# A change to a kernel

A Trainium2 kernel in raw Bass. Each change is traced through the code before it is run; then its result is given, and at the end why.

## The inputs

From the reference program:

~~~python
kernel_name = 'mk_early_fusion_d2_tok_img768_r4_3fa488'
~~~

The reference program's inputs, by name, type and shape:

~~~text
x: float32 [16, 1, 224, 224]
txt: float32 [16, 128, 192]
L0_tok_W: float32 [192, 256]
L0_attn_W_A: float32 [192, 12]
L0_attn_W_V: float32 [192, 192]
L0_attn_W_proj: float32 [192, 192]
L0_attn_b_proj: float32 [192]
L0_ffn_in_weight: float32 [768, 192]
L0_ffn_in_bias: float32 [768]
L0_ffn_out_weight: float32 [768, 192]
L1_attn_sc_token: float32 [1, 196, 192]
L1_attn_W_qkv: float32 [192, 576]
L1_attn_W_proj: float32 [192, 192]
L1_attn_b_proj: float32 [192]
L1_ffn_w_router: float32 [4, 192]
L1_ffn_gamma1: float32 [192]
L1_ffn_beta1: float32 [192]
L1_ffn_w1: float32 [1344, 192]
L1_ffn_b1: float32 [1344]
L1_ffn_w2: float32 [384, 960]
L1_ffn_b2: float32 [384]
~~~

## The kernel

This version passes the check below. Parts that the changes do not touch are left out, as marked.

~~~python
import numpy as np
import concourse.bass as bass
from concourse import mybir
from contextlib import ExitStack
B = 16
IMG, TXT, SC = 196, 128, 196
N = IMG + TXT
# ... lines 8 to 13 stand in the diff
TK2, KT2 = P, T
FH = 768
FT = FH // 128
E, CAP = 4, N // 2
# ... lines 18 to 20 left out
FW = 82
SCALE = float(D) ** -0.5
Q_PARTS = (0, 0, 0, 1, 1, 2)
K_PARTS = (0, 1, 2, 0, 1, 0)
GROUPS = 3
class Ring:
    def __init__(self, name, banks, fillings, signal, first):
        self.banks, self.uses, self.start, self.size = banks, [], {}, {}
        for step, uses in fillings:
            self.start[step], self.size[step] = len(self.uses), len(uses)
            self.uses += uses
        self.full = signal(name + "_full", len(self.uses), first=first)
        self.free = {e: signal(f"{name}_free_{e}", self.uses.count(e), first=first) for e in sorted(set(self.uses))}
    def skip(self, eng, who, i, step):
        if step not in self.start:
            return
        u, n = self.start[step], self.size[step]
        if who == "pe":
# ... lines 39 to 43 left out
            eng.wait_ge(self.full.sem, self.full.at(i, u))
            eng.sem_inc(self.full.sem, n)
        elif self.uses[u:u + n].count(who):
            s = self.free[who]
            eng.wait_ge(s.sem, s.at(i, self.uses[:u].count(who)))
            eng.sem_inc(s.sem, self.uses[u:u + n].count(who))
    def order(self, u):
        return self.uses[:u + 1].count(self.uses[u])
    def filled(self, eng, i, u):
        eng.wait_ge(self.full.sem, self.full.at(i, u + 1))
# ... lines 54 to 65 left out
    def at(self, u):
        return self.banks[:, u % 2, :]
class Signal:
    def __init__(self, sem, per, primed=1, first=0):
        self.sem, self.per, self.primed, self.first = sem, per, primed, first
    def at(self, i, n):
        return (i + self.primed) * self.per + n
def build(nc, A):
    fp32, bf16, i32 = mybir.dt.float32, mybir.dt.bfloat16, mybir.dt.int32
    ALU, ACT, AX = mybir.AluOpType, mybir.ActivationFunctionType, mybir.AxisListType
    ctx = ExitStack()
    with ctx:
        def sb(name, shape, dt=fp32):
            return ctx.enter_context(nc.sbuf_tensor(name, shape, dt))
        primed = []
        def signal(name, per=1, prime=1, first=0):
            s = Signal(ctx.enter_context(nc.semaphore(name)), per, prime - first, first)
            if per and prime:
# ... lines 84 to 115 stand in the diff
        h = sb("h", [P, T, C])
        xn = sb("xn", [P, T, C])
        st = sb("st", [P, T, 6])
        mv = sb("mv", [P, T, 2])
# ... lines 120 to 144 stand in the diff
        mp = sb("mp", [P, T, 3, 4], bf16)
        mT = sb("mT", [12, N], bf16)
        NP = 12
        prob = sb("prob", [128, NP, N])
        av = sb("av", [128, GROUPS, N])
# ... lines 150 to 155 left out
        lg = sb("lg", [P, T, E])
        lmx = sb("lmx", [P, T])
        nta = sb("nta", [P, T])
# ... lines 159 to 173 stand in the diff
        fin = sb("fin", [P, T, C])
        lin = ctx.enter_context(nc.psum_tensor("lin", [128, 2, 512], fp32))
        mps = ctx.enter_context(nc.psum_tensor("mps", [128, 2, 512], fp32))
        sps = ctx.enter_context(nc.psum_tensor("sps", [128, 3, 512], fp32))
        aps = ctx.enter_context(nc.psum_tensor("aps", [128, 512], fp32))
        def dram(name, shape, dt=fp32):
# ... lines 180 to 186 stand in the diff
        TAIL = {0: ["den"], 1: ["norm"], 3: ["proj4"], 4: ["t4"], 5: ["log"], 6: ["exp", "ln5"], 7: ["prob"],
                8: ["prt", "t5"]}
        LATE = {0: ["hidden"], 1: ["out"], 2: ["t3"], 5: ["qk"], "end": ["values"]}
        EARLY = {3: ["tok"], 6: ["t1"], 7: ["zv"], 8: ["zt"], 9: ["dft"], 12: ["inv"], 13: ["proj"], "end": ["t2"]}
        TAIL2 = {0: ["den"], 1: ["norm", "gate"], 2: ["final"]}
        MOE = {0: ["count"], 1: ["qk"], 4: ["hidden"], "end": ["values"]}
        OUT = {3: ["out"]}
        d, a = ["dve"], ["act"]
        BANKS = {"tok": a, "t1": a * 2, "zv": d + a * 2, "zt": d, "dft": d * 2, "inv": a * 2, "proj": d * 2, "t2": a * 2,
                 "hidden": a * 6, "out": d * 2, "t3": a * 2, "qk": d * 4, "values": a * 2,
                 "den": d, "norm": d * GROUPS, "proj4": d * 2, "t4": a * 2, "log": d, "prt": d, "t5": a * 2,
                 "gate": a * 2, "final": d * 2, "count": d * 2}
        def fillings(slots, streams, att=None):
# ... lines 200 to 209 left out
        class Attention:
# ... lines 211 to 228 left out
            def maxima(self, slot):
# ... lines 230 to 235 left out
                size = self.mu // parts
# ... lines 237 to 243 left out
        one = Attention("own_shared", KT1, TK1, 2, v1, [TAIL], -2)
        two = Attention("own", KT2, TK2, 1, v2, [TAIL2], -1)
        back, last = one.ring, two.ring
        front = Ring("front", lin, fillings(one.slots, [LATE, EARLY]), signal, -2)
        moe = Ring("moe", lin, fillings(two.slots, [OUT, MOE]), signal, -1)
        F, R, M, O = front.start, back.start, moe.start, last.start
# ... lines 250 to 283 left out
        loads, setup_dve, setup_pe, setup_act, setup_pool, sc_first, sc_rest, sc_mid, sc_pieces, sc_scr, sc_pack = (
# ... lines 285 to 295 left out
        of_ready = signal("of_ready")
# ... lines 297 to 304 left out
        moe_in = signal("moe_in", 32)
        tail_in = signal("tail_in", 32)
        yT_ready = signal("yT_ready", 2)
        fin_ready = signal("fin_ready")
# ... lines 309 to 314 stand in the diff
            (w_in, A["w_in"]), (b_in, A["b_in"]), (w_out, A["w_out"]), (w_qkv, A["w_qkv"]),
            (w_r, A["w_r"]), (gamma, A["gamma"]), (beta, A["beta"]), (w_1, A["w_1"]),
            (w_2, A["w_2"]), (ident, A["ident"]), (dft, A["dft"]), (idft, A["idft"]),
            (spread, A["spread"]), (gather, A["gather"]), (emask, A["emask2"]), (emaskc, A["emask"])]
        NLOAD = len(LOADS) + 3 * H + 3 + 1
        def tiles2(bank):
            return bank.rearrange("p (t c) -> p t c", t=2)[:, :, 0:C]
        @block.sync
        def _(sp):
            for s in primed:
                sp.sem_inc(s.sem, s.at(s.first, 0))
            for dst, src in LOADS:
                sp.dma_start(dst.ap(), src).then_inc(loads.sem, 16)
            sp.wait_ge(setup_pool.sem, 2)
            for hd in range(H):
                r = 32 * (hd % 4)
                sp.dma_start(w_p1[r:r + D, hd // 4, :], A["w_p1"][hd * D:(hd + 1) * D, :]).then_inc(loads.sem, 16)
                for s in range(2):
                    sp.dma_start(w_2a[r:r + D, s, hd // 4, :],
                                 A["w_2a"][s, hd * D:(hd + 1) * D, :]).then_inc(loads.sem, 16)
# ... lines 335 to 341 stand in the diff
                             piece[:, 2 + m, :, 0:SC]).then_inc(sc_scr.sem, 16)
            sp.wait_ge(sc_scr.sem, 32)
            for r, s in enumerate(K_PARTS):
                sp.dma_start(kpack[r * D:(r + 1) * D, :, N:NK1],
                             scr[1, s, :, 0:SC].rearrange("(h d) n -> d h n", d=D)).then_inc(sc_pack.sem, 16)
# ... lines 347 to 363 left out
            def max_rows(att, i, slot):
                q = att.maxima(slot)[0]
                if att.batch(i, q) is None:
                    return
                att.ring.emptied(sp, i, att.ring.start["row", slot])
                for s in range(3):
                    sp.dma_start(qpack[6 * D + s:6 * D + s + 1, 4 * q:4 * q + 4, :],
                                 mT[4 * s:4 * s + 4, :]).then_inc(att.rows_in.sem, 16)
            def first_loop(i):
# ... lines 373 to 379 left out
                if has(i, 1, B):
                    back.emptied(sp, i, R["prt"])
                    sp.sem_inc(gate_sp.sem)
                    sp.dma_start(pr_d[bass.ds(j * E, E), :], prT[:, :]).then_inc(spilled.sem, 16)
                    back.emptied(sp, i, R["t5"] + 1)
                    sp.dma_start(y_d[j], yA[:, :, :]).then_inc(spilled.sem, 16)
# ... lines 386 to 396 left out
            sp.dma_start(sel_d.rearrange("b e n -> (b e) n"), selall[:, :]).then_inc(picks_out.sem, 16)
            sp.dma_start(gate_d.rearrange("b e n -> (b e) n"), gateall[:, :]).then_inc(picks_out.sem, 16)
            sp.wait_ge(picks_out.sem, 32)
            def second_loop(i):
# ... lines 401 to 414 stand in the diff
                if has(i, -1, B - 2):
                    pack(two, i + 1, 0)
                    pack(two, i + 1, 1)
                max_rows(two, i, 3 * KT2 - 2)
                if has(i, -1, B - 2):
                    pack(two, i + 1, 2)
            loops(sp, second_loop, True)
# ... lines 422 to 437 stand in the diff
                pool.wait_ge(sc_mid.sem, m - 1)
                nc.gpsimd.tensor_tensor(piece[:, m, 2, 0:SC], rest[:, m, 0:SC], piece[:, m, 1, 0:SC],
                                        ALU.subtract).then_inc(sc_pieces.sem, 1)
            pool.wait_ge(loads.sem, 16 * NLOAD)
            def load_x(j):
                front.filled(pool, j - 3, F["tok"])
                front.emptied(pool, j - 3, F["proj"] + 1)
                pool.dma_start(pT[:, :, :], A["x"][j]).then_inc(x_in.sem, 16)
                pool.dma_start(hin[IMG - P:P, 1, :], A["txt"][j, 0:2 * P - IMG, :]).then_inc(x_in.sem, 16)
                pool.dma_start(hin[:, 2, :], A["txt"][j, 2 * P - IMG:TXT, :]).then_inc(x_in.sem, 16)
# ... lines 448 to 453 left out
            def parts(att, ring, j):
                for m in range(4):
# ... lines 456 to 460 left out
                    nc.gpsimd.tensor_tensor(piece[:, m, 2, :], rest[:, m, :], piece[:, m, 1, :],
                                            ALU.subtract).then_inc(att.third.sem, 1)
            def first_loop(i):
                if has(i, -2, B - 3):
                    load_x(i + 2)
                if has(i, 1, B):
                    pool.wait_ge(lna_done.sem, lna_done.at(i - 1, 1))
                    pool.wait_ge(spilled.sem, spilled.at(i - 1, 0))
                    nc.gpsimd.tensor_tensor(hx[:, :, :], ha[:, :, :], xna[:, :, :], ALU.add).then_inc(hx_ready.sem, 1)
# ... lines 470 to 484 left out
            parts(two, moe, 0)
            with pool.Fori(0, B - 1) as i:
                parts(two, moe, i + 1)
            pool.wait_ge(x_in.sem, x_in.at(B - 1, 48))
# ... lines 489 to 506 stand in the diff
                    ring.filled(act, i, u)
                    nc.scalar.activation(g[:, f, :], ring.at(u)[:, 0:N], ACT.Gelu,
                                         bias=b_in[:, f:f + 1] if bias else 0.0).then_inc(ring.free["act"].sem, 1)
            def first_parts(att, ring, j, i):
                for m in range(4):
# ... lines 512 to 514 left out
                    nc.scalar.copy(piece[:, m, 0, :], ring.at(u)[0:KC, 0:N]).then_inc(att.first.sem, 1)
            def values(att, ring, j, i, nt):
                act.wait_ge(att.summed.sem, att.summed.at(j, 0))
                for k in range((nt + 1) // 2):
# ... lines 519 to 525 stand in the diff
                if step == "tok":
                    front.filled(act, i, F["tok"])
                    act.wait_ge(x_in.sem, x_in.at(j, 48))
                    b = tiles2(front.at(F["tok"]))
                    nc.scalar.copy(hin[:, 0, :], b[0:P, 0, :])
                    nc.scalar.copy(hin[0:IMG - P, 1, :], b[0:IMG - P, 1, :]).then_inc(front.free["act"].sem, 1)
                elif step in ("t1", "t2"):
                    transposed(front, i, step, xT)
                elif step == "zv":
                    act.wait_ge(nmz_ready.sem, nmz_ready.at(j, 1))
                    nc.scalar.activation(zexp[:, :], front.at(F["zv"])[0:H, 0:N], ACT.Exp, bias=nmz[:, 0:1],
                                         accum_out=zsum[:, 0:1]).then_inc(zexp_ready.sem, 1)
# ... lines 538 to 544 stand in the diff
                    hidden(front, i, True)
                elif step == "t3":
                    transposed(front, i, step, xS)
                elif step == "qk":
                    first_parts(one, front, j, i)
                elif step == "values":
                    values(one, front, j, i, 4)
# ... lines 552 to 556 left out
                elif step == "t5":
                    act.wait_ge(spilled.sem, spilled.at(j, 0))
                    for k in range(2):
                        u = R["t5"] + k
                        back.filled(act, i, u)
                        nc.scalar.activation(yA[0:KC, k, :], back.at(u)[0:KC, 0:N], ACT.Identity,
                                             bias=beta[:, k:k + 1], scale=gamma[:, k:k + 1]).then_inc(back.free["act"].sem, 1)
            def second_step(j, i, step):
# ... lines 565 to 571 left out
                elif step == "gate":
                    act.wait_ge(fin_ready.sem, fin_ready.at(j, 0))
                    for k, tiles in ((0, slice(0, 2)), (1, slice(2, 3))):
                        u = O["gate"] + k
                        last.filled(act, i, u)
                        nc.scalar.copy(gm[:, tiles, :], tiles2(last.at(u))[0:P, 0:2 - k]).then_inc(last.free["act"].sem, 1)
            def quad(att, i, slot):
                if slot == "end":
                    return
                for n in range(4 * slot, 4 * slot + 4):
                    act.wait_ge(att.scored.sem, att.scored.at(i, n + 1))
                    act.wait_ge(att.summed.sem, att.summed.at(i, n - NP + 1))
                    nc.scalar.activation(prob[0:att.rows, n % NP, :], sps[0:att.rows, n % 3, 0:N], ACT.Exp,
# ... lines 585 to 587 left out
            def rows(att, i, b, slot):
                q, u = att.maxima(slot)[0], att.ring.start["row", slot]
                att.ring.filled(act, i, u)
                act.wait_ge(att.rows_in.sem, att.rows_in.at(b, 48 * q))
                nc.scalar.copy(mT[:, :], att.ring.at(u)[0:12, 0:N // 2].bitcast(bf16)).then_inc(att.ring.free["act"].sem, 1)
            loops(act, lambda i: iteration(act, "act", i, False, quad, maxima, rows, first_step), False)
# ... lines 594 to 599 stand in the diff
            nc.vector.tensor_tensor(w_2a[:, 0], w_2a[:, 0], w_2a[:, 1], ALU.add).then_inc(setup_dve.sem, 1)
            nc.vector.tensor_tensor(b_2[:, 0], b_2[:, 0], b_2[:, 1], ALU.add).then_inc(setup_dve.sem, 1)
            for m in range(2):
# ... lines 603 to 609 stand in the diff
                links[0] += 1
                ins.then_inc(dve_link.sem, 1)
                dve.wait_ge(dve_link.sem, links[0])
# ... lines 613 to 615 left out
            def layernorm(src, dst, eps, signals):
                for t in range(T):
                    done = nc.vector.bn_stats(st[:, t, :], src[:, t, :])
                link(done)
# ... lines 620 to 633 left out
            def residual(ring, i, step, dst, add):
                u = ring.start[step]
                for k in range(2):
                    ring.filled(dve, i, u + k)
                    t = slice(0, 2) if k == 0 else slice(2, 3)
                    nc.vector.tensor_tensor(dst[:, t, :], tiles2(ring.at(u + k))[0:P, 0:2 - k, :], add[:, t, :],
                                            ALU.add).then_inc(ring.free["dve"].sem, 1)
                ring.emptied(dve, i, u + 1)
            def rests(att, ring, j, i):
                for m in range(4):
# ... lines 644 to 647 left out
                    nc.vector.tensor_tensor(rest[:, m, :], ring.at(u)[0:KC, 0:N], piece[:, m, 0, :],
                                            ALU.subtract).then_inc(ring.free["dve"].sem, 1)
            def first_step(j, i, step):
                free = front.free["dve"].sem
                if step == "tok":
                    front.emptied(dve, i, F["tok"])
                    layernorm(hin, xn, 1e-5, ln_done)
                elif step == "zv":
                    front.filled(dve, i, F["zv"])
                    nc.vector.tensor_reduce(nmz[:, 0:1], front.at(F["zv"])[0:H, 0:N], AX.X, ALU.max,
                                            negate=True).then_inc(nmz_ready.sem, 1)
                    dve.wait_ge(zexp_ready.sem, zexp_ready.at(j, 1))
                    link(nc.vector.reciprocal(zrec[:, :], zsum[:, :]))
                    nc.vector.tensor_scalar(zexp[:, :], zexp[:, :], zrec[:, 0:1], 1.0 / N, ALU.mult,
# ... lines 662 to 668 stand in the diff
                    front.filled(dve, i, F["dft"])
                    link(nc.vector.tensor_copy(zf[:, 0, :, :], vr[:, :, C:C + H]))
                    front.filled(dve, i, F["dft"] + 1)
                    link(nc.vector.tensor_copy(zf[:, 1, :, :], vi[:, :, C:C + H]))
                    def times(dst, v, part):
                        for f in range(2):
                            done = nc.vector.tensor_tensor(
                                dst[:, f, :].rearrange("p (h d) -> p h d", d=D),
                                v[:, f, 0:C].rearrange("p (h d) -> p h d", d=D),
                                zf[:, part, f, :].rearrange("p (h a) -> p h a", a=1).broadcast_to([FW, H, D]), ALU.mult)
# ... lines 679 to 689 stand in the diff
                    layernorm(h, xn, 1e-5, ln_done)
                elif step == "out":
# ... lines 692 to 707 left out
                elif step == "log":
# ... lines 709 to 714 left out
                    done.then_inc(back.free["dve"].sem, 1)
                    back.emptied(dve, i, u)
                    nc.vector.tensor_copy(nta[:, :], lmx[:, :]).then_inc(lg_ready.sem, 1)
                elif step == "prob":
                    dve.wait_ge(pe_ready.sem, pe_ready.at(j, 1))
                    link(nc.vector.tensor_reduce(lmx[:, :], pr[:, :, :], AX.X, ALU.add))
                    link(nc.vector.reciprocal(nta[:, :], lmx[:, :]))
# ... lines 722 to 724 left out
                elif step == "prt":
                    u = R["prt"]
                    back.filled(dve, i, u)
                    dve.wait_ge(spilled.sem, spilled.at(j, 0))
                    nc.vector.tensor_copy(prT[:, :], back.at(u)[0:E, 0:N]).then_inc(back.free["dve"].sem, 1)
# ... lines 730 to 736 stand in the diff
                    ring.filled(dve, i, u + q)
                    nc.vector.tensor_tensor(av[:, q, :], av[:, q, :], ring.at(u + q)[:, 0:N],
                                            ALU.mult).then_inc(ring.free["dve"].sem, 1)
            def quad(att, i, slot):
                n = GROUPS * att.kt if slot == "end" else slot
                if n and n % att.kt == 0:
                    q = n // att.kt - 1
                    dve.wait_ge(att.summed.sem, att.summed.at(i, 4 * n))
                    nc.vector.tensor_copy(av[:, q, :], aps[:, 0:N]).then_inc(att.copied.sem, 1)
            def maxima(att, i, b, slot):
                ring, u0 = att.ring, att.ring.start["max", slot]
                q, units, complete = att.maxima(slot)
                for u, n in enumerate(units, u0):
                    hd, t, s = n // (T * att.halves), n // att.halves % T, n % att.halves
                    ring.filled(dve, i, u)
                    nc.vector.tensor_reduce(mxh[:, hd, t, s:s + 1], ring.at(u)[0:P, 0:att.width], AX.X, ALU.max,
                                            negate=att.halves == 1).then_inc(ring.free["dve"].sem, 1)
# ... lines 754 to 765 left out
                nc.vector.tensor_tensor(mp[:, :, 2, :], mr[:, :, :], mp[:, :, 1, :], ALU.subtract).then_inc(att.maxed.sem, 1)
            def rows(att, i, b, slot):
                pass
# ... lines 769 to 775 left out
            link(nc.vector.tensor_copy(work[:, 0:N], pall[:, :]))
            for _ in range(ROUNDS):
                link(nc.vector.max(top8[:, :], work[:, :]))
                link(nc.vector.match_replace(work[:, :], top8[:, :], work[:, :], -1.0))
# ... lines 780 to 782 left out
            def second_step(j, i, step):
                if step == "count":
                    dve.wait_ge(moe_in.sem, moe_in.at(j, 32))
# ... lines 786 to 792 stand in the diff
                elif step == "out":
                    for k in range(2):
                        u = M["out"] + k
                        moe.filled(dve, i, u)
                        for t in range(2 - k):
                            done = nc.vector.tensor_tensor(acc[:, 2 * k + t, :], tiles2(moe.at(u))[0:P, t, :], b_2[:, 0, :], ALU.add)
                        done.then_inc(moe.free["dve"].sem, 1)
# ... lines 800 to 803 left out
                elif step == "final":
                    residual(last, i, step, acc, acc)
                    last.emptied(dve, i, O["gate"] + 1)
                    dve.wait_ge(tail_in.sem, tail_in.at(j, 32))
                    dve.wait_ge(stored.sem, stored.at(j, 0))
                    link(nc.vector.tensor_tensor(fin[:, :, :], acc[:, :, :], gm[:, :, :], ALU.mult))
                    nc.vector.tensor_tensor(fin[:, :, :], fin[:, :, :], hxb[:, :, :], ALU.add).then_inc(fin_ready.sem, 1)
            def second_loop(i):
                restart()
                iteration(dve, "dve", i, True, quad, maxima, rows, second_step)
            loops(dve, second_loop, True)
        @block.tensor
# ... lines 816 to 822 stand in the diff
                              start=k == 0, stop=k == 1)
                done.then_inc(setup_pe.sem, 1)
            for k in range(2):
                done = mm(mps[0:TK1, 0, 0:C], xS[:, k, (KT1 - 1) * TK1:NK1], w_qkv[:, k, 2 * C:], start=k == 0, stop=k == 1)
# ... lines 827 to 830 left out
            def transposes(ring, j, i, step, src, signals, n):
                pe.wait_ge(signals.sem, signals.at(j, n))
                for c in range(2):
# ... lines 834 to 837 left out
                    done.then_inc(ring.full.sem, 1)
            def by_token(ring, i, u, acts, weights, rows, nt):
                for t in range(nt):
                    if t % 2 == 0:
                        b = ring.bank(pe, i, u + t // 2)
                    for k, (x, w) in enumerate(zip(acts, weights)):
                        done = mm(tiles2(b)[0:rows, t % 2, :], x[:, t * rows:(t + 1) * rows], w,
# ... lines 845 to 857 stand in the diff
                n4 = GROUPS * kt if slot == "end" else slot
                if n4 == 0:
                    ring = front if att is one else moe
                    ring.emptied(pe, i - 1, ring.start["values"] + 1)
                if n4 < GROUPS * kt:
# ... lines 863 to 865 left out
                    for n in range(4 * n4, 4 * n4 + 4):
                        pe.wait_ge(att.exped.sem, att.exped.at(i, n - 2))
                        mm(sps[0:rows, n % 3, 0:N], kpack[:, 4 * q + n % 4, k * rows:(k + 1) * rows],
                           qpack[:, 4 * q + n % 4, :], start=True, stop=True).then_inc(att.scored.sem, 1)
                if n4 > 0:
                    q, k = divmod(n4 - 1, kt)
                    if k == 0:
                        pe.wait_ge(att.copied.sem, att.copied.at(i, q))
# ... lines 874 to 880 stand in the diff
                if units[0] == 0:
                    pe.wait_ge(att.pack_in[q].sem, att.pack_in[q].at(b, 192))
                for u, n in enumerate(units, att.ring.start["max", slot]):
                    hd, t, s = n // (T * att.halves), n // att.halves % T, n % att.halves
                    bank = att.ring.bank(pe, i, u)
                    mm(bank[0:P, 0:att.width], qpack[0:6 * D, 4 * q + hd, t * P:(t + 1) * P],
                       kpack[0:6 * D, 4 * q + hd, s * att.width:(s + 1) * att.width],
                       start=True, stop=True).then_inc(att.ring.full.sem, 1)
            def rows(att, i, b, slot):
                bank = att.ring.bank(pe, i, att.ring.start["row", slot])
                pe.wait_ge(att.maxed.sem, att.maxed.at(b, att.maxima(slot)[0] + 1))
                pe.sem_inc(gate_pe.sem)
                for t in range(T):
                    done = nc.tensor.transpose(bank[0:12, t * (P // 2):(t + 1) * (P // 2)].bitcast(bf16),
                                               mp[:, t].rearrange("p s h -> p (s h)"), identb[0:P, 0:P])
                done.then_inc(att.ring.full.sem, 1)
            def denominators(att, j, i):
# ... lines 898 to 901 left out
                done.then_inc(att.ring.full.sem, 1)
            def spread_out(ring, i):
                ring.emptied(pe, i, ring.start["den"])
                for q in range(GROUPS):
                    b = ring.bank(pe, i, ring.start["norm"] + q)
                    mm(b[:, 0:N], spread[:, q, :], rc[:, :], start=True, stop=True).then_inc(ring.full.sem, 1)
            def pair(x, w, c0=0):
                return [x[:, k, :] for k in range(2)], [w[:, k, c0:] for k in range(2)]
            def first_step(j, i, step):
                u = F.get(step, R.get(step))
                if step == "tok":
# ... lines 913 to 918 left out
                    done.then_inc(front.full.sem, 1)
                elif step == "t1":
                    transposes(front, j, i, step, xn, ln_done, 1)
                elif step == "zv":
# ... lines 923 to 926 left out
                    done.then_inc(front.full.sem, 1)
                    by_token(front, i, u + 1, *pair(xT, w_v0), P, T)
                elif step == "zt":
# ... lines 930 to 934 left out
                    done.then_inc(front.full.sem, 1)
                elif step == "dft":
                    for part in range(2):
# ... lines 938 to 943 left out
                        done.then_inc(front.full.sem, 1)
                elif step == "inv":
                    pe.wait_ge(of_ready.sem, of_ready.at(j, 1))
                    for m in range(2):
                        b = front.bank(pe, i, u + m)
                        for n in range(4):
                            done = mm(b[0:KC, 0:N], of[:, n // 2, n % 2, m * KC:(m + 1) * KC], idft[:, n // 2, n % 2, :],
                                      start=n == 0, stop=n == 3)
                        done.then_inc(front.full.sem, 1)
                elif step == "proj":
                    front.emptied(pe, i, F["inv"] + 1)
                    by_token(front, i, u, *pair(aT, w_p0), P, T)
                elif step == "t2":
# ... lines 957 to 963 stand in the diff
                elif step == "t3":
# ... lines 965 to 971 stand in the diff
                    denominators(one, j, i)
                elif step == "norm":
                    spread_out(back, i)
                elif step == "proj4":
                    back.emptied(pe, i, R["norm"] + GROUPS - 1)
                    by_token(back, i, u, [av[:, k, :] for k in range(GROUPS)], [w_p1[:, k, :] for k in range(GROUPS)], P, T)
                elif step == "t4":
                    transposes(back, j, i, step, xna, lna_done, 1)
                elif step == "log":
# ... lines 981 to 986 left out
                    done.then_inc(back.full.sem, 1)
                elif step == "prt":
                    b = back.bank(pe, i, u)
                    pe.wait_ge(pr_ready.sem, pr_ready.at(j, 1))
                    for t in range(T):
                        done = nc.tensor.transpose(b[0:E, t * P:(t + 1) * P], pr[:, t, :], ident[0:P, 0:P])
                    done.then_inc(back.full.sem, 1)
                elif step == "t5":
                    transposes(back, j, i, step, xn5, lna_done, 2)
            def second_step(j, i, step):
                if step == "count":
# ... lines 998 to 1012 stand in the diff
                elif step == "den":
                    denominators(two, j, i)
                elif step == "norm":
                    spread_out(last, i)
                elif step == "gate":
                    pe.wait_ge(tail_in.sem, tail_in.at(j, 32))
                    by_token(last, i, O["gate"], [gate[:, :]], [emaskc[:, :]], P, T)
                elif step == "final":
                    last.emptied(pe, i, O["norm"] + GROUPS - 1)
                    by_token(last, i, O["final"], [av[:, k, :] for k in range(GROUPS)],
                             [w_2a[:, 0, k, :] for k in range(GROUPS)], P, T)
            loops(pe, lambda i: iteration(pe, "pe", i, False, quad, maxima, rows, first_step), False)
            loops(pe, lambda i: iteration(pe, "pe", i, True, quad, maxima, rows, second_step), True)
def kernel(**inputs):
    import numpy as _np
    import concourse.bacc as _bacc
    from concourse import mybir as _mybir
    from concourse.bass_utils import run_bass_kernel_spmd as _run
# ... lines 1031 to 1036 stand in the diff
    ang = 2 * _np.pi * ((k[:, None] * _np.arange(N)[None, :]) % N) / N
    both = _np.stack([_np.cos(ang) * live, _np.sin(ang) * live * ((k % (N // 2)) != 0)[:, None]])
    weight = _np.where((k % (N // 2)) == 0, 1.0, 2.0)[:, None]
    dft = both.reshape(2, 2, FW, T, P).transpose(4, 3, 0, 1, 2)
    idft = (both * weight / N).reshape(2, 2, FW, N).transpose(2, 0, 1, 3)
    width = C // 2 ** (E - 1 - _np.arange(E))
    emask = (_np.arange(C)[None, :] < width[:, None])
    gather, spread = _np.zeros((128, GROUPS, H)), _np.zeros((H, GROUPS, 128))
    for hd in range(H):
        r = 32 * (hd % 4)
        gather[r + D, hd // 4, hd] = 1.0
        spread[hd, hd // 4, r:r + 32] = 1.0
    bias = _np.zeros((1, 2, FH + 3 * C), _np.float32)
    bias[0, 1] = a["L1_ffn_b1"].reshape(-1)
    arrays = {
# ... lines 1052 to 1082 stand in the diff
    for name, v in arrays.items():
        v = _np.ascontiguousarray(v)
        ins[f"in_{name}"] = v
        aps[name] = nc.dram_tensor(f"in_{name}", v.shape, _mybir.dt.from_np(v.dtype), kind="ExternalInput").ap()
    aps["out"] = nc.dram_tensor("out_0", (B, N, C), _mybir.dt.float32, kind="ExternalOutput").ap()
    build(nc, aps)
    r = _run(nc, [ins], core_ids=[0])
    return r.results[0]["out_0"]
~~~

## The check

Each version is built for the chip and then run in the instruction-level simulator with its race detector on. The run must end, and the outputs must be finite and agree with the reference within bounds. A version can fail by a data race, a semaphore race, a deadlock, NaN or inf, wrong values, a read of memory that it has not written, or a refusal by the build. The simulator fills memory that was never written with NaN and refuses most reads of bytes that still belong to an earlier tile.

## Change 1, to the kernel above

~~~diff
--- before.py
+++ after.py
@@ -8,6 +8,7 @@
 C = 192
 P, T = 108, 3
 KC = 96
+KP = 128
 H, D = 12, 16
 NK1 = N + SC
 TK1, KT1 = 104, 5
@@ -84,32 +85,32 @@
                 primed.append(s)
             return s
         w_tok = sb("w_tok", [128, 2, C])
-        w_a = sb("w_a", [KC, 2, H])
-        w_v0 = sb("w_v0", [KC, 2, C])
-        w_p0 = sb("w_p0", [KC, 2, C])
+        w_a = sb("w_a", [KP, 2, H])
+        w_v0 = sb("w_v0", [KP, 2, C])
+        w_p0 = sb("w_p0", [KP, 2, C])
         b_p0 = sb("b_p0", [P, C])
-        w_in = sb("w_in", [KC, 2, FH])
+        w_in = sb("w_in", [KP, 2, FH])
         b_in = sb("b_in", [128, FT])
         w_out = sb("w_out", [128, FT, C])
-        w_qkv = sb("w_qkv", [KC, 2, 3 * C])
+        w_qkv = sb("w_qkv", [KP, 2, 3 * C])
         w_p1 = sb("w_p1", [128, GROUPS, C])
         b_p1 = sb("b_p1", [P, C])
         w_r = sb("w_r", [KC, 2, E])
         gamma = sb("gamma", [KC, 2])
         beta = sb("beta", [KC, 2])
-        w_1 = sb("w_1", [KC + 1, 2, FH + 3 * C])
+        w_1 = sb("w_1", [KP, 2, FH + 3 * C])
         w_2 = sb("w_2", [128, 2, FT, C])
         w_2a = sb("w_2a", [128, 2, GROUPS, C])
         b_2 = sb("b_2", [P, 2, C])
         ident = sb("ident", [128, 128])
         identb = sb("identb", [128, 128], bf16)
-        dft = sb("dft", [P, T, 2, 2, FW])
-        idft = sb("idft", [FW, 2, 2, N])
-        rc = sb("rc", [H, N])
+        dft = sb("dft", [KP, T, 2, 2, FW])
+        idft = sb("idft", [KP, 2, 2, N])
+        rc = sb("rc", [KP, N])
         gather = sb("gather", [128, GROUPS, H])
-        spread = sb("spread", [H, GROUPS, 128])
-        emask = sb("emask", [E, 2 * (KC + 1)])
-        emaskc = sb("emaskc", [E, C])
+        spread = sb("spread", [KP, GROUPS, 128])
+        emask = sb("emask", [KP, 2 * KP])
+        emaskc = sb("emaskc", [KP, C])
         pT = sb("pT", [128, 2, IMG])
         hin = sb("hin", [P, T, C])
         hb = sb("hb", [P, T, C])
@@ -120,25 +121,25 @@
         var = sb("var", [P, T])
         rs = sb("rs", [P, T])
         nt = sb("nt", [P, T])
-        xT = sb("xT", [KC, 2, N])
-        xS = sb("xS", [KC, 2, NK1])
+        xT = sb("xT", [KP, 2, N])
+        xS = sb("xS", [KP, 2, NK1])
         nmz = sb("nmz", [H, 1])
         zsum = sb("zsum", [H, 1])
         zrec = sb("zrec", [H, 1])
         zexp = sb("zexp", [H, N])
-        vz = sb("vz", [P, T, C + H])
+        vz = sb("vz", [KP, T, C + H])
         zf = sb("zf", [FW, 2, 2, H])
         ta = sb("ta", [FW, 2, C])
         tb = sb("tb", [FW, 2, C])
-        of = sb("of", [FW, 2, 2, C])
-        aT = sb("aT", [KC, 2, N])
+        of = sb("of", [KP, 2, 2, C])
+        aT = sb("aT", [KP, 2, N])
         g = sb("g", [128, FT, N])
         piece = sb("piece", [KC, 4, 3, N], bf16)
         rest = sb("rest", [KC, 4, N])
-        qpack = sb("qpack", [6 * D + 3, H, N], bf16)
-        kpack = sb("kpack", [6 * D + 3, H, NK1], bf16)
-        v1 = sb("v1", [TK1, KT1, H, 32])
-        v2 = sb("v2", [TK2, KT2, H, 32])
+        qpack = sb("qpack", [KP, H, N], bf16)
+        kpack = sb("kpack", [KP, H, NK1], bf16)
+        v1 = sb("v1", [KP, KT1, H, 32])
+        v2 = sb("v2", [KP, KT2, H, 32])
         mxh = sb("mxh", [P, 4, T, 2])
         mx = sb("mx", [P, T, 4])
         mr = sb("mr", [P, T, 4])
@@ -159,15 +160,15 @@
         pr = sb("pr", [P, T, E])
         prT = sb("prT", [E, N])
         hx = sb("hx", [P, T, C])
-        yA = sb("yA", [KC + 1, 2, N])
+        yA = sb("yA", [KP, 2, N])
         pall = sb("pall", [B * E, N])
         work = sb("work", [B * E, N + PAD])
         top8 = sb("top8", [B * E, 8])
         selall = sb("selall", [B * E, N])
         gateall = sb("gateall", [B * E, N])
-        sel = sb("sel", [E, N])
-        gate = sb("gate", [E, N])
-        yT = sb("yT", [KC + 1, 2, N])
+        sel = sb("sel", [KP, N])
+        gate = sb("gate", [KP, N])
+        yT = sb("yT", [KP, 2, N])
         gm = sb("gm", [P, T, C])
         acc = sb("acc", [P, T, C])
         hxb = sb("hxb", [P, T, C])
@@ -180,7 +181,7 @@
             return nc.dram_tensor(name, shape, dt, kind="Internal").ap()
         scr = dram("scr", (2, 3, C, N), bf16)
         hx_d = dram("hx_d", (B, P, T, C))
-        y_d = dram("y_d", (B, KC + 1, 2, N))
+        y_d = dram("y_d", (B, KP, 2, N))
         pr_d = dram("pr_d", (B * E, N))
         sel_d = dram("sel_d", (B, E, N))
         gate_d = dram("gate_d", (B, E, N))
@@ -309,6 +310,7 @@
         stored = signal("stored", 16)
         dve_link = signal("dve_link", 0)
         gate_pe, gate_pool, gate_sp = signal("gate_pe", 0), signal("gate_pool", 0), signal("gate_sp", 0)
+        SETUP_POOL, SETUP_DVE = 11, 13
         block = ctx.enter_context(nc.Block())
         LOADS = [
             (w_tok, A["w_tok"]), (w_a, A["w_a"]), (w_v0, A["w_v0"]), (w_p0, A["w_p0"]),
@@ -335,7 +337,8 @@
             sp.dma_start(b_p0[:, :], A["b_p0"].partition_broadcast(P)).then_inc(loads.sem, 16)
             sp.dma_start(b_p1[:, :], A["b_p1"].partition_broadcast(P)).then_inc(loads.sem, 16)
             sp.dma_start(b_2[:, :, :], A["b_2"].partition_broadcast(P)).then_inc(loads.sem, 16)
-            sp.dma_start(xS[:, :, N:NK1], A["sc"]).then_inc(loads.sem, 16)
+            sp.dma_start(xS[0:KC, :, N:NK1], A["sc"]).then_inc(loads.sem, 16)
+            sp.wait_ge(setup_dve.sem, SETUP_DVE)
             sp.wait_ge(sc_pieces.sem, 2)
             for m in range(2):
                 sp.dma_start(scr[1, :, m * KC:(m + 1) * KC, 0:SC].rearrange("s p n -> p s n"),
@@ -401,14 +404,14 @@
                 if has(i, -1, B - 2):
                     moe.filled(sp, i - 1, M["values"] + 1)
                     sp.dma_start(yT[:, :, :], y_d[i + 1]).then_inc(moe_in.sem, 16)
-                    sp.dma_start(sel[:, :], sel_d[i + 1]).then_inc(moe_in.sem, 16)
+                    sp.dma_start(sel[0:E, :], sel_d[i + 1]).then_inc(moe_in.sem, 16)
+                max_rows(two, i, KT2 - 2)
                 if has(i, 1, B):
                     sp.wait_ge(fin_ready.sem, fin_ready.at(i - 1, 1))
                     sp.dma_start(A["out"][i - 1].rearrange("(t p) c -> p t c", p=P), fin[:, :, :]).then_inc(stored.sem, 16)
                 if has(i, 0, B - 1):
-                    sp.dma_start(gate[:, :], gate_d[i]).then_inc(tail_in.sem, 16)
+                    sp.dma_start(gate[0:E, :], gate_d[i]).then_inc(tail_in.sem, 16)
                     sp.dma_start(hxb[:, :, :], hx_d[i]).then_inc(tail_in.sem, 16)
-                max_rows(two, i, KT2 - 2)
                 if has(i, -1, B - 2):
                     to_dram(two, i + 1)
                 max_rows(two, i, 2 * KT2 - 2)
@@ -422,16 +425,14 @@
             sp.wait_ge(stored.sem, stored.at(B - 1, 16))
         @block.gpsimd
         def _(pool):
-            nc.gpsimd.memset(w_p1[:, :, :], 0.0).then_inc(setup_pool.sem, 1)
-            nc.gpsimd.memset(w_2a[:, :, :, :], 0.0).then_inc(setup_pool.sem, 1)
-            nc.gpsimd.memset(v1[:, :, :, :], 0.0).then_inc(setup_pool.sem, 1)
-            nc.gpsimd.memset(v2[:, :, :, :], 0.0).then_inc(setup_pool.sem, 1)
-            pool.wait_ge(setup_pool.sem, 4)
-            nc.gpsimd.memset(v1[:, :, :, D:D + 1], 1.0).then_inc(setup_pool.sem, 1)
-            nc.gpsimd.memset(v2[:, :, :, D:D + 1], 1.0).then_inc(setup_pool.sem, 1)
-            pool.wait_ge(setup_pool.sem, 6)
-            nc.gpsimd.memset(kpack[6 * D:6 * D + 3, :, :], 1.0).then_inc(setup_pool.sem, 1)
-            nc.gpsimd.memset(yA[KC:KC + 1, :, :], 1.0).then_inc(setup_pool.sem, 1)
+            for n, (x, value) in enumerate(((w_p1[:, :, :], 0.0), (w_2a[:, :, :, :], 0.0), (xS[KC:KP, :, :], 0.0),
+                                            (v1[:, :, :, :], 0.0), (v2[:, :, :, :], 0.0), (kpack[KC:KP, :, :], 0.0),
+                                            (yA[KC:KP, :, :], 0.0), (v1[:, :, :, D:D + 1], 1.0),
+                                            (v2[:, :, :, D:D + 1], 1.0), (kpack[6 * D:6 * D + 3, :, :], 1.0),
+                                            (yA[KC:KC + 1, :, :], 1.0))):
+                if n:
+                    pool.wait_ge(setup_pool.sem, n)
+                nc.gpsimd.memset(x, value).then_inc(setup_pool.sem, 1)
             for m in range(2, 4):
                 pool.wait_ge(sc_rest.sem, m - 1)
                 nc.gpsimd.tensor_copy(piece[:, m, 1, 0:SC], rest[:, m, 0:SC]).then_inc(sc_mid.sem, 1)
@@ -489,18 +490,19 @@
         @block.scalar
         def _(act):
             act.wait_ge(loads.sem, 16 * NLOAD)
+            act.wait_ge(setup_dve.sem, SETUP_DVE)
             for m in range(2):
                 act.wait_ge(setup_pe.sem, m + 1)
                 nc.scalar.copy(piece[:, 2 + m, 0, 0:SC], lin[0:KC, m, 0:SC]).then_inc(sc_first.sem, 1)
             act.wait_ge(setup_pe.sem, 3)
-            act.wait_ge(setup_pool.sem, 8)
-            nc.scalar.copy(v1[:, KT1 - 1, :, 0:D],
+            act.wait_ge(setup_pool.sem, SETUP_POOL)
+            nc.scalar.copy(v1[0:TK1, KT1 - 1, :, 0:D],
                            mps[0:TK1, 0, 0:C].rearrange("p (h d) -> p h d", d=D)).then_inc(setup_act.sem, 1)
             def transposed(ring, i, step, dst):
                 for k in range(2):
                     u = ring.start[step] + k
                     ring.filled(act, i, u)
-                    nc.scalar.copy(dst[:, k, 0:N], ring.at(u)[0:KC, 0:N]).then_inc(ring.free["act"].sem, 1)
+                    nc.scalar.copy(dst[0:KC, k, 0:N], ring.at(u)[0:KC, 0:N]).then_inc(ring.free["act"].sem, 1)
             def hidden(ring, i, bias):
                 for f in range(FT):
                     u = ring.start["hidden"] + f
@@ -519,7 +521,7 @@
                     u = ring.start["values"] + k
                     ring.filled(act, i, u)
                     for s in range(min(2, nt - 2 * k)):
-                        done = nc.scalar.copy(att.values[:, 2 * k + s, :, 0:D],
+                        done = nc.scalar.copy(att.values[0:att.rows, 2 * k + s, :, 0:D],
                                               tiles2(ring.at(u))[0:att.rows, s, :].rearrange("p (h d) -> p h d", d=D))
                     done.then_inc(ring.free["act"].sem, 1)
             def first_step(j, i, step):
@@ -538,7 +540,7 @@
                     for k, tiles in ((0, slice(0, 2)), (1, slice(2, 3))):
                         u = F["zv"] + 1 + k
                         front.filled(act, i, u)
-                        nc.scalar.copy(vz[:, tiles, 0:C], tiles2(front.at(u))[0:P, 0:2 - k]).then_inc(front.free["act"].sem, 1)
+                        nc.scalar.copy(vz[0:P, tiles, 0:C], tiles2(front.at(u))[0:P, 0:2 - k]).then_inc(front.free["act"].sem, 1)
                 elif step == "inv":
                     transposed(front, i, step, aT)
                 elif step == "hidden":
@@ -594,6 +596,9 @@
             loops(act, lambda i: iteration(act, "act", i, True, quad, maxima, rows, second_step), True)
         @block.vector
         def _(dve):
+            for x in (xT[KC:KP, :, :], aT[KC:KP, :, :], vz[KC:KP, :, :], of[64:KP, :, :, :], rc[:, :], sel[:, :],
+                      gate[:, :], qpack[KC:KP, :, :], prob[KC:KP, :, :]):
+                nc.vector.memset(x, 0.0).then_inc(setup_dve.sem, 1)
             dve.wait_ge(loads.sem, 16 * NLOAD)
             nc.vector.tensor_copy(identb[:, :], ident[:, :]).then_inc(setup_dve.sem, 1)
             nc.vector.tensor_tensor(w_2[:, 0], w_2[:, 0], w_2[:, 1], ALU.add).then_inc(setup_dve.sem, 1)
@@ -603,7 +608,7 @@
                 dve.wait_ge(sc_first.sem, m + 1)
                 nc.vector.tensor_tensor(rest[:, 2 + m, 0:SC], lin[0:KC, m, 0:SC], piece[:, 2 + m, 0, 0:SC],
                                         ALU.subtract).then_inc(sc_rest.sem, 1)
-            dve.wait_ge(setup_dve.sem, 4)
+            dve.wait_ge(setup_dve.sem, SETUP_DVE)
             dve.wait_ge(sc_pieces.sem, 2)
             links = [0]
             def link(ins):
@@ -662,7 +667,7 @@
                                             ALU.mult).then_inc(free, 1)
                 elif step == "zt":
                     front.filled(dve, i, F["zt"])
-                    nc.vector.tensor_copy(vz[:, :, C:C + H], front.at(F["zt"])[0:P, 0:T * H]
+                    nc.vector.tensor_copy(vz[0:P, :, C:C + H], front.at(F["zt"])[0:P, 0:T * H]
                                           .rearrange("p (t h) -> p t h", t=T)).then_inc(free, 1)
                 elif step == "dft":
                     vr, vi = (front.at(F["dft"] + s)[0:FW].rearrange("p (f c) -> p f c", f=2) for s in range(2))
@@ -679,11 +684,11 @@
                         return done
                     times(ta, vr, 0)
                     link(times(tb, vi, 1))
-                    link(nc.vector.tensor_tensor(of[:, 0], ta[:, :, :], tb[:, :, :], ALU.add))
+                    link(nc.vector.tensor_tensor(of[0:FW, 0], ta[:, :, :], tb[:, :, :], ALU.add))
                     times(ta, vi, 0).then_inc(free, 1)
                     times(tb, vr, 1).then_inc(free, 1)
                     front.emptied(dve, i, F["dft"] + 1)
-                    nc.vector.tensor_tensor(of[:, 1], ta[:, :, :], tb[:, :, :], ALU.subtract).then_inc(of_ready.sem, 1)
+                    nc.vector.tensor_tensor(of[0:FW, 1], ta[:, :, :], tb[:, :, :], ALU.subtract).then_inc(of_ready.sem, 1)
                 elif step == "proj":
                     dve.wait_ge(hb_ready.sem, hb_ready.at(j, 1))
                     residual(front, i, step, h, hb)
@@ -730,7 +735,7 @@
             def invert(ring, i):
                 u = ring.start["den"]
                 ring.filled(dve, i, u)
-                nc.vector.reciprocal(rc[:, :], ring.at(u)[0:H, 0:N]).then_inc(ring.free["dve"].sem, 1)
+                nc.vector.reciprocal(rc[0:H, :], ring.at(u)[0:H, 0:N]).then_inc(ring.free["dve"].sem, 1)
             def normalise(att, i):
                 ring, u = att.ring, att.ring.start["norm"]
                 for q in range(GROUPS):
@@ -786,7 +791,7 @@
                     for k in range(2):
                         u = M["count"] + k
                         moe.filled(dve, i, u)
-                        nc.vector.tensor_tensor(yT[:, k, :], yT[:, k, :], moe.at(u)[0:KC + 1, 0:N],
+                        nc.vector.tensor_tensor(yT[:, k, :], yT[:, k, :], moe.at(u)[:, 0:N],
                                                 ALU.mult).then_inc(moe.free["dve"].sem, 1)
                 elif step == "qk":
                     rests(two, moe, j, i)
@@ -816,7 +821,8 @@
         def _(pe):
             mm = nc.tensor.matmul
             pe.wait_ge(loads.sem, 16 * NLOAD)
-            pe.wait_ge(setup_dve.sem, 4)
+            pe.wait_ge(setup_dve.sem, SETUP_DVE)
+            pe.wait_ge(setup_pool.sem, SETUP_POOL)
             for m in range(2):
                 for k in range(2):
                     done = mm(lin[0:KC, m, 0:SC], w_qkv[:, k, C + m * KC:C + (m + 1) * KC], xS[:, k, N:NK1],
@@ -845,13 +851,12 @@
                                   start=k == 0, stop=k == len(acts) - 1)
                     if t % 2 == 1 or t == nt - 1:
                         done.then_inc(ring.full.sem, 1)
-            def by_channel(ring, i, step, x, w, c0, size, count, bias):
+            def by_channel(ring, i, step, x, w, c0, size, count):
                 for m in range(count):
                     b = ring.bank(pe, i, ring.start[step] + m)
                     c = c0 + m * size
                     for k in range(2):
-                        r = KC + 1 if bias and k else KC
-                        done = mm(b[0:size, 0:N], w[0:r, k, c:c + size], x[0:r, k, 0:N], start=k == 0, stop=k == 1)
+                        done = mm(b[0:size, 0:N], w[:, k, c:c + size], x[:, k, 0:N], start=k == 0, stop=k == 1)
                     done.then_inc(ring.full.sem, 1)
             def quad(att, i, slot):
                 kt, rows = att.kt, att.rows
@@ -874,7 +879,7 @@
                     for n in range(4 * n4 - 4, 4 * n4):
                         j = n % 4
                         pe.wait_ge(att.exped.sem, att.exped.at(i, n + 1))
-                        mm(aps[32 * j:32 * j + 32, 0:N], att.values[:, k, 4 * q + j, :], prob[0:rows, n % NP, :],
+                        mm(aps[32 * j:32 * j + 32, 0:N], att.values[:, k, 4 * q + j, :], prob[:, n % NP, :],
                            start=k == 0, stop=k == kt - 1).then_inc(att.summed.sem, 1)
             def maxima(att, i, b, slot):
                 q, units, complete = att.maxima(slot)
@@ -957,7 +962,7 @@
                     transposes(front, j, i, step, xn, ln_done, 2)
                 elif step == "hidden":
                     front.emptied(pe, i - 1, F["t2"] + 1)
-                    by_channel(front, i, step, xT, w_in, 0, 128, FT, False)
+                    by_channel(front, i, step, xT, w_in, 0, 128, FT)
                 elif step == "out":
                     front.emptied(pe, i, F["hidden"] + FT - 1)
                     by_token(front, i, u, [g[:, k, :] for k in range(FT)], [w_out[:, k, :] for k in range(FT)], P, T)
@@ -965,7 +970,7 @@
                     transposes(front, j, i, step, xn, ln_done, 3)
                 elif step == "qk":
                     front.emptied(pe, i, F["t3"] + 1)
-                    by_channel(front, i, step, xS, w_qkv, 0, KC, 4, False)
+                    by_channel(front, i, step, xS, w_qkv, 0, KC, 4)
                 elif step == "values":
                     by_token(front, i, u, *pair(xS, w_qkv, 2 * C), TK1, 4)
                 elif step == "den":
@@ -998,15 +1003,14 @@
                     pe.wait_ge(moe_in.sem, moe_in.at(j, 32))
                     for m in range(2):
                         b = moe.bank(pe, i, M["count"] + m)
-                        mm(b[0:KC + 1, 0:N], emask[:, m * (KC + 1):(m + 1) * (KC + 1)], sel[:, :], start=True, stop=True).then_inc(moe.full.sem, 1)
+                        mm(b[:, 0:N], emask[:, m * KP:(m + 1) * KP], sel[:, :], start=True, stop=True).then_inc(moe.full.sem, 1)
                 elif step == "qk":
                     moe.emptied(pe, i, M["count"] + 1)
-                    by_channel(moe, i, step, yT, w_1, FH, KC, 4, True)
+                    by_channel(moe, i, step, yT, w_1, FH, KC, 4)
                 elif step == "hidden":
-                    by_channel(moe, i, step, yT, w_1, 0, 128, FT, True)
+                    by_channel(moe, i, step, yT, w_1, 0, 128, FT)
                 elif step == "values":
-                    by_token(moe, i, M["values"], [yT[0:KC, 0, :], yT[:, 1, :]],
-                             [w_1[0:KC, 0, FH + 2 * C:], w_1[:, 1, FH + 2 * C:]], P, T)
+                    by_token(moe, i, M["values"], *pair(yT, w_1, FH + 2 * C), P, T)
                 elif step == "out":
                     moe.emptied(pe, i - 1, M["hidden"] + FT - 1)
                     by_token(moe, i, M["out"], [g[:, f, :] for f in range(FT)], [w_2[:, 0, f, :] for f in range(FT)], P, T)
@@ -1031,6 +1035,10 @@
     a = {k: _np.asarray(v) for k, v in inputs.items()}
     def rows(w, r):
         return w.reshape(-1, r, w.shape[1]).transpose(1, 0, 2)
+    def padded(w, axis=0):
+        pad = [(0, 0)] * w.ndim
+        pad[axis] = (0, KP - w.shape[axis])
+        return _np.pad(w, pad)
     nh = a["x"].shape[2] // 16
     k = _np.minimum(_np.arange(2 * FW), NF)
     live = (_np.arange(2 * FW) < NF)[:, None]
@@ -1052,31 +1060,32 @@
         "x": a["x"].reshape(B, nh, 16, nh, 16).transpose(0, 2, 4, 1, 3).reshape(B, 2, 128, IMG).transpose(0, 2, 1, 3),
         "txt": a["txt"],
         "w_tok": rows(a["L0_tok_W"].T, 128),
-        "w_a": rows(a["L0_attn_W_A"], KC),
-        "w_v0": rows(a["L0_attn_W_V"], KC),
-        "w_p0": rows(a["L0_attn_W_proj"], KC),
+        "w_a": padded(rows(a["L0_attn_W_A"], KC)),
+        "w_v0": padded(rows(a["L0_attn_W_V"], KC)),
+        "w_p0": padded(rows(a["L0_attn_W_proj"], KC)),
         "b_p0": a["L0_attn_b_proj"],
-        "w_in": rows(a["L0_ffn_in_weight"].T, KC),
+        "w_in": padded(rows(a["L0_ffn_in_weight"].T, KC)),
         "b_in": a["L0_ffn_in_bias"].reshape(FT, 128).T,
         "w_out": rows(a["L0_ffn_out_weight"], 128),
         "sc": rows(a["L1_attn_sc_token"][0].T, KC),
-        "w_qkv": rows(a["L1_attn_W_qkv"], KC),
+        "w_qkv": padded(rows(a["L1_attn_W_qkv"], KC)),
         "w_p1": a["L1_attn_W_proj"],
         "b_p1": a["L1_attn_b_proj"],
         "w_r": rows(a["L1_ffn_w_router"].T, KC),
         "gamma": a["L1_ffn_gamma1"].reshape(2, KC).T,
         "beta": a["L1_ffn_beta1"].reshape(2, KC).T,
-        "w_1": _np.concatenate([rows(a["L1_ffn_w1"].T, KC), bias], 0),
+        "w_1": padded(_np.concatenate([rows(a["L1_ffn_w1"].T, KC), bias], 0)),
         "w_2": a["L1_ffn_w2"][:, :FH].reshape(2, C, FT, 128).transpose(3, 0, 2, 1),
         "w_2a": a["L1_ffn_w2"][:, FH:].reshape(2, C, C).transpose(0, 2, 1),
         "b_2": a["L1_ffn_b2"].reshape(2, C),
         "ident": _np.eye(128, dtype=_np.float32),
-        "dft": dft.astype(_np.float32),
-        "idft": idft.astype(_np.float32),
-        "spread": spread.astype(_np.float32),
+        "dft": padded(dft.astype(_np.float32)),
+        "idft": padded(idft.astype(_np.float32)),
+        "spread": padded(spread.astype(_np.float32)),
         "gather": gather.astype(_np.float32),
-        "emask": emask.astype(_np.float32),
-        "emask2": _np.concatenate([emask[:, :KC], 0 * emask[:, :1], emask[:, KC:], emask[:, :1]], 1).astype(_np.float32),
+        "emask": padded(emask.astype(_np.float32)),
+        "emask2": padded(_np.concatenate([padded(emask[:, :KC], 1), padded(_np.concatenate([emask[:, KC:], emask[:, :1]], 1), 1)],
+                                         1).astype(_np.float32)),
     }
     nc = _bacc.Bacc("TRN2", target_bir_lowering=False, num_devices=1)
     ins, aps = {}, {}
~~~

### Trace

1. Hunks in order.
- Constant `KP = 128`.
- Weights, `dft`, `idft`, `rc`, `spread`, `emask`, `emaskc` grow to 128 partitions; `emask` width goes from 194 to 256.
- `xT`, `xS`, `vz`, `of`, `aT`, `qpack`, `kpack`, `v1`, `v2`, `yA`, `sel`, `gate`, `yT`, `y_d` grow to KP rows.
- `SETUP_POOL, SETUP_DVE = 11, 13`.
- SP: the `sc` load goes into `xS[0:KC]`; new `sp.wait_ge(setup_dve.sem, SETUP_DVE)`.
- SP second loop: `sel[0:E]`, `gate[0:E]`; `max_rows(two, i, KT2 - 2)` moves ahead of the store and the `tail_in` loads.
- Pool: 11 chained memsets on `setup_pool`.
- ACT: new setup waits; copies into `v1`, `dst`, `att.values`, `vz` are sliced to the old rows.
- DVE: 9 memsets on `setup_dve`, wait raised to 13, writes to `vz`, `of`, `rc` sliced, "count" multiplies 128 rows.
- PE: waits on both setup semaphores; `by_channel`, the `aps` matmul, "count" and "values" contract over 128 rows.
- Host: `padded` on the matching arrays.

2. Counts. Pool's tuple has 11 entries, matching 11. DVE has 9 memsets plus `identb`, `w_2`, `w_2a`, `b_2`, which is 13. `NLOAD` is unchanged because no load is added. SBUF growth per partition is `emask` only: 62 × 4 = 248 bytes.

3. Can a setup wait be met early? Pool waits `setup_pool >= n` before memset n, so at most one is in flight. SP's `setup_pool >= 2` therefore still means `w_p1` and `w_2a`, entries 0 and 1. All printed waits on `setup_dve` ask for the full 13, which only the complete set of increments reaches.

4. Deadlock in setup? DVE reaches 13 after `loads >= 16 * NLOAD`. SP issues the `sc` DMA, the last load, before it waits for 13. Those loads need only `setup_pool >= 2`. PE then waits for 13 and 11, produces `setup_pe`, ACT gives `sc_first`, DVE gives `sc_rest`, and Pool gives `sc_pieces` after its memsets. The chain has no cycle.

5. Overlapping memsets on Pool. `v1` zero (entry 3) precedes its ones column (7), `kpack[96:128]` zero (5) precedes `kpack[96:99]` one (9), and `yA[96:128]` zero (6) precedes row 96 one (10). The chained wait orders each pair. `xS[96:128]` and the `sc` DMA into `xS[0:96]` touch different partitions. Start partitions 96, 64 and 0 are quadrant starts; all memset targets are SBUF, legal for GpSimd.

6. DVE memsets against later writers.
- `qpack[96:128]` overlaps rows 96 to 98, written by SP in `max_rows`, which comes after SP's wait for 13.
- `sel` and `gate` are loaded by SP later still, behind the same wait.
- `vz[96:128]` overlaps rows 96 to 107 and `prob[96:128]` overlaps rows 96 to 103 or 107, written by ACT after `act.wait_ge(setup_dve.sem, SETUP_DVE)`.
- `of[64:128]` overlaps rows 64 to 81, and `rc`, `vz` are rewritten by DVE itself, after `dve.wait_ge(setup_dve.sem, SETUP_DVE)`.
The nine targets are distinct tensors, so back-to-back memsets share no bytes.

7. Padded rows read by PE. `xT`, `aT`, `xS` rows 96 to 127 are zero against zero-padded `w_*`. `vz` 108 to 127 meets padded `dft`; `of` 82 to 127 meets padded `idft`; `rc` 12 to 127 meets padded `spread`; `gate` and `sel` 4 to 127 meet padded masks. For scores, rows 99 to 127 are zero in both packs, and row 96 to 98 keep ones against the maxima. `maxima` still uses `0:6 * D`. Each of these rows has a writer before PE passes its two setup waits.

8. `prob[:, n % NP, :]` against `att.values[:, k, ...]`. The ones column now covers all 128 rows of `v1` and `v2`, so any nonzero `prob` row above `rows` would inflate the denominator. In attention one, ACT writes rows 0 to 103; rows 104 to 127 stay zero from the memset. Attention two writes rows 0 to 107, only in the second `loops` call, and rows 108 to 127 stay zero. ACT runs `loops(..., False)` wholly before `loops(..., True)`, so rows 104 to 107 are never stale while attention one reads; `exped` and `summed` still guard each slot.

9. MoE bias row. `emask2` becomes [128, 256]: half 0 is `emask[:, :96]` padded, half 1 is `emask[:, 96:]`, then `emask[:, :1]` at column 96, padded. `yA` rows: 96 is one, 97 to 127 zero, spilled whole through `y_d`. After "count", `yT[96, 0]` is 1 × 0 and `yT[96, 1]` is the count; the matmul writes all 128 partitions of `b[:, 0:324]`, so the PSUM read is written. `w_1[96, 0]` is `bias[0, 0]`, zero. The sums equal the old ones.

10. Shapes in unprinted code. "log" uses `w_r`, still `[KC, 2, E]`, while `xT` and `xS` are now 128 rows. Its lines 981 to 986, and those of "zv", "dft" and `denominators`, are left out; "t4" has no printed ACT destination. These cannot be judged from the printed lines.

11. The moved `max_rows(two, i, KT2 - 2)`, slot 1. It waits `last.emptied(sp, i, start["row", 1])`. Can it block what that needs? With `TAIL2`, slot 1 holds "norm" and "gate" and slot 2 holds "final". Before the change SP waited `fin_ready.at(i - 1, 1)` ahead of this call. PE's "gate" waits `tail_in.at(j, 32)`. If j is i − 1, as `has(i, 1, B)` and `fin_ready.at(i - 1, 1)` indicate, those loads were issued in SP trip i − 1. Trip 1: "gate" for batch 0 uses loads from trip 0, where no store occurs. Trip 8: row fill at slot 1 needs loads of trip 7, already issued. Trip 16: `att.batch` decides; only the store remains. The row at slot 1 needs no action of SP's later in trip i, except `rows_in.at(b, 48 * q)`, from earlier rows DMAs.

12. Does the move drop an order? The `qpack` row DMA no longer follows `fin_ready` of batch i − 1. It reads `mT` behind `emptied`, and ACT rewrites `mT` only after `rows_in`. It writes rows 96 to 98 of heads 4q to 4q + 3. The row fill comes from PE's `rows`, whose `then_inc(full)` follows earlier score matmuls; the Trainium skill, "TensorE: Matmul & The Clock Gate", states that matmuls finish in program order. The other two `max_rows` calls rest on that `emptied` wait. The `gate` and `hxb` loads still follow `fin_ready.at(i - 1, 1)` in trips 1 to 15, which closes their write-after-read. Which group q slot 1 serves is in lines left out.

13. Weighing. Counts agree, each padded row is zeroed and ordered before its first reader, and the arithmetic is unchanged. The riskiest new access is PE's full-height read of `prob` against the 128-row ones column, closed by the `prob[KC:KP]` memset and `pe.wait_ge(setup_dve.sem, SETUP_DVE)`. Residual risk lies in the moved `max_rows` and unprinted operands. The forecast is a pass.

Verdict before the run: it passes the check (chance of passing: 77 in 100).

### Result

The version passed the check.

## Why change 1 passed

A near version failed with a data race:

~~~text
RaceCondition: Serialization hazard (Pool instruction with Q7 core 6 writing SBUF partitions 96-111 then Pool instruction with Q7 core 0 writing SBUF partitions 96-111): the earlier instruction is Pool instruction #6 and engine Pool is only synchronized with Pool instructions through #4 when the current instruction issues; two Q7 cores both reading, or both writing, the same 16 SBUF partitions at the same time can corrupt data and hang the Pool engine (seen on trn2 hardware). Make the Pool engine wait for the earlier instruction's completion before it issues the current one.
Earlier instruction:
[cut]
~~~

From that version to this one:

~~~diff
--- before.py
+++ after.py
@@ -426,16 +426,12 @@
         @block.gpsimd
         def _(pool):
-            nc.gpsimd.memset(w_p1[:, :, :], 0.0).then_inc(setup_pool.sem, 1)
-            nc.gpsimd.memset(w_2a[:, :, :, :], 0.0).then_inc(setup_pool.sem, 1)
-            nc.gpsimd.memset(xS[KC:KP, :, :], 0.0).then_inc(setup_pool.sem, 1)
-            nc.gpsimd.memset(v1[:, :, :, :], 0.0).then_inc(setup_pool.sem, 1)
-            nc.gpsimd.memset(v2[:, :, :, :], 0.0).then_inc(setup_pool.sem, 1)
-            nc.gpsimd.memset(kpack[KC:KP, :, :], 0.0).then_inc(setup_pool.sem, 1)
-            nc.gpsimd.memset(yA[KC:KP, :, :], 0.0).then_inc(setup_pool.sem, 1)
-            pool.wait_ge(setup_pool.sem, 7)
-            nc.gpsimd.memset(v1[:, :, :, D:D + 1], 1.0).then_inc(setup_pool.sem, 1)
-            nc.gpsimd.memset(v2[:, :, :, D:D + 1], 1.0).then_inc(setup_pool.sem, 1)
-            nc.gpsimd.memset(kpack[6 * D:6 * D + 3, :, :], 1.0).then_inc(setup_pool.sem, 1)
-            nc.gpsimd.memset(yA[KC:KC + 1, :, :], 1.0).then_inc(setup_pool.sem, 1)
+            for n, (x, value) in enumerate(((w_p1[:, :, :], 0.0), (w_2a[:, :, :, :], 0.0), (xS[KC:KP, :, :], 0.0),
+                                            (v1[:, :, :, :], 0.0), (v2[:, :, :, :], 0.0), (kpack[KC:KP, :, :], 0.0),
+                                            (yA[KC:KP, :, :], 0.0), (v1[:, :, :, D:D + 1], 1.0),
+                                            (v2[:, :, :, D:D + 1], 1.0), (kpack[6 * D:6 * D + 3, :, :], 1.0),
+                                            (yA[KC:KC + 1, :, :], 1.0))):
+                if n:
+                    pool.wait_ge(setup_pool.sem, n)
+                nc.gpsimd.memset(x, value).then_inc(setup_pool.sem, 1)
             for m in range(2, 4):
                 pool.wait_ge(sc_rest.sem, m - 1)
~~~

The padding could most easily have broken in the Pool setup, where the change adds memsets that start at partition 96 (`xS[KC:KP]`, `kpack[KC:KP]`, `yA[KC:KP]`) among memsets that start at partition 0. The rule comes from the message: two Q7 cores must not write the same 16 SBUF partitions at once, even in different tensors. Cores count from the operand's start partition, so a memset over 128 partitions writes 96-111 from core 6, and one starting at 96 writes them from core 0.

The near version issued seven memsets back to back, first waiting at `pool.wait_ge(setup_pool.sem, 7)`. The message names core 6 earlier and core 0 later; likely `w_2a[:, :, :, :]` followed by `xS[KC:KP, :, :]`, which share no bytes. The Trainium skill, "GPSIMD Engine Reference", states that consecutive Pool instructions form no barrier between cores.

Here `if n: pool.wait_ge(setup_pool.sem, n)` holds memset n until the n earlier ones have completed, so one of the 11 is in flight. The original kernel's unchained memsets were protected otherwise: the first six started at partition 0, and the two starting at 96 followed `pool.wait_ge(setup_pool.sem, 6)`. Behaviour on the chip: not run.

The trace in hindsight. Steps 3 and 5 named the deciding line, the chained `setup_pool` wait, but credited it only with exact semaphore counts and with ordering overlapping bytes; the hazard between Q7 cores across different tensors, which failed the near version, was never tested. Step 10 left the unprinted operands of "log", "zv", "dft" and `denominators` open; the pass settles their shapes for the build. Steps 11 and 12 rested on left-out lines: j = i − 1 was inferred, and the group served by slot 1 was unknown. The run shows no deadlock or race from the moved `max_rows` in the simulator.

To carry over. When a change adds Pool compute instructions whose operand starts at a partition other than 0, check each against its Pool neighbours by partition range rather than by tensor: where different Q7 cores would both read or both write the same 16 partitions, a wait that covers the earlier instruction's completion, or an explicit drain, must stand between them.
